# A change to a kernel

A Trainium2 kernel in raw Bass. Each change is traced through the code before it is run; then its result is given, and at the end why.

## The inputs

From the reference program:

~~~python
kernel_name = 'mk_seq_postln_d2_jaxref_r4_341c7e'
~~~

The reference program's inputs, by name, type and shape:

~~~text
L0_attn_x: float32 [4, 512, 512]
L0_attn_qk_w: float32 [512, 512]
L0_attn_vg_w: float32 [1024, 512]
L0_attn_o_w: float32 [512, 512]
L0_attn_a_w: float32 [16, 512]
L0_attn_b_w: float32 [16, 512]
L0_attn_b_bias: float32 [16]
L0_attn_beta_bias: float32 [16]
L0_attn_A_log: float32 [16]
L0_attn_dt_bias: float32 [16]
L0_attn_q_conv_w: float32 [256, 1, 4]
L0_attn_k_conv_w: float32 [256, 1, 4]
L0_attn_v_conv_w: float32 [512, 1, 4]
L0_ffn_gate_weight: float32 [8, 512]
L0_ffn_gate_up_weights: float32 [8, 704, 512]
L0_ffn_down_weights: float32 [8, 512, 352]
L0_ffn_shared_gate_up: float32 [1408, 512]
L0_ffn_shared_down: float32 [512, 704]
L1_attn_in_proj_w: float32 [2048, 512]
L1_attn_conv_w: float32 [1024, 4]
L1_attn_conv_b: float32 [1024]
L1_attn_x_proj_w: float32 [160, 1024]
L1_attn_dt_proj_w: float32 [1024, 128]
L1_attn_dt_proj_b: float32 [1024]
L1_attn_A_log: float32 [1024, 16]
L1_attn_D: float32 [1024]
L1_attn_out_proj_w: float32 [512, 1024]
L1_ffn_W_up: float32 [2048, 512]
L1_ffn_W_gate: float32 [2048, 512]
L1_ffn_W_down: float32 [512, 2048]
~~~

## The kernel

This version passes the check below. Parts that the changes do not touch are left out, as marked.

~~~python
from contextlib import ExitStack
import numpy as np
import concourse.bass as bass
from concourse import mybir
F32 = mybir.dt.float32
F32R = mybir.dt.float32r
U32 = mybir.dt.uint32
ALU = mybir.AluOpType
ACT = mybir.ActivationFunctionType
AX_X = mybir.AxisListType.X
ds = bass.ds
P = 128
B, T, D = 4, 512, 512
KT = D // P
NTOK = B * T
H, DK, DV = 16, 16, 32
CH = 16
NCH = T // CH
# ... lines 19 to 21 left out
NQKV = 8
NPROJ = 12
E, FE = 8, 352
# ... lines 25 to 32 left out
EPS_RMS = float(np.finfo(np.float32).eps)
# ... lines 34 to 42 left out
def build(nc, a, out):
    ctx = ExitStack()
    with ctx:
# ... lines 46 to 75 left out
        ar = sb("arena", [P, 47104])
        def view(at, size, pat=None, **kw):
            v = ar[:, at:at + size]
            return v.rearrange(pat, **kw) if pat else v
# ... lines 80 to 88 left out
        V = view(28672, 8192, "p (l c v) -> p l c v", l=TL, c=NCH)
        V16 = view(28672, 8192, "p (g n v) -> p g n v", g=HG, n=B * NCH)
# ... lines 91 to 99 left out
        PM = view(EX + 6144, 4096, "p (j l i) -> p j l i", j=CH, l=2 * TL)
        PT = view(12288, 4096, "p (j l i) -> p j l i", j=CH, l=2 * TL)
        ptmp = view(16384, 3600)
        KQX = view(EX, 4096, "p (s l w m) -> p s l w m", s=2, l=TL, w=2)
        KX, QX = KQX[:, :, :, 0], KQX[:, :, :, 1]
        TX = view(EX + 4096, 2048, "p (s l m) -> p s l m", s=2, l=TL)
        AX_ = view(EX + 6144, 2048, "p (s l m) -> p s l m", s=2, l=TL)
        KDX = view(EX + 8192, 2048, "p (s l m) -> p s l m", s=2, l=TL)
        tmpA = sb("tmpA", [P, 4, 512])
        dec = sb("dec", [P, 4, TL * NCH])
        bcol, nbg, gC, dcol = (dec[:, i].rearrange("p (l c) -> p l c", l=TL) for i in range(4))
        tA = tmpA[:].rearrange("p a t -> p (a t)")
        S = tA[:, 0:512].rearrange("p (s l v) -> p s l v", s=2, l=TL)
        R = tA[:, 512:1024].rearrange("p (s l v) -> p s l v", s=2, l=TL)
        Vn = tA[:, 1024:1536].rearrange("p (s l v) -> p s l v", s=2, l=TL)
        kst = tA[:, 1536:2048].rearrange("p (g w m) -> p g w m", g=HG, w=2)
        small = sb("small", [P, 64])
        cst = sb("cst", [P, a["cst"].shape[1]])
        c0 = [0]
        def const(n):
            c0[0] += n
            return cst[:, c0[0] - n:c0[0]]
# ... lines 122 to 128 stand in the diff
        dl16 = const(CH * CH).rearrange("p (j i) -> p j i", j=CH)
        iota8 = const(8)
        convw = const(NQKV * 4).rearrange("p (c j) -> p c j", c=NQKV)
        hp = const(4)
        wab = const(KT * 32).rearrange("p (k m) -> p k m", k=KT)
        gw = const(KT * E).rearrange("p (k e) -> p k e", k=KT)
        mamc = const(NDT * 6).rearrange("p (c j) -> p c j", c=NDT)
        mamd = const(NDT)
        malog = const(NDT * NS).rearrange("p (c n) -> p c n", c=NDT)
        epsc = sb("epsc", [P, 4])
        onesd = sb("onesd", [P, P])
        r_ix = sb("r_ix", [P, 4, 8], U32)
        dtb2 = sb("dtb2", [P, NDT])
        negA2 = sb("negA2", [P, NDT * NS])
        tsc = sb("tsc", [P, 24])
        negA = sb("negA", [H, 1])
        bb = sb("bb", [H, 1])
        psum = ctx.enter_context(nc.psum_tensor("psum", [P, 8, 512], F32))
        g_scr = scratch("g_scr", (B, P, 4 * T))
        v_tok = scratch("v_tok", (B, T, H * DV))
        o_fm = scratch("o_fm", (B, H * DV, T))
        m_scr = scratch("m_scr", (P, TL * T))
        t_scr = scratch("t_scr", (P, TL * T))
# ... lines 152 to 158 stand in the diff
        f_dh f_ds f_hh f_hl xh_ok xl_ok cl_ok tw_in th_ok tl_ok ab_ok sum_mm sc_ok tq_ok t_g t_u t_s
        t_up t_act t_dn ach2 dch2 dch3""".split()
        names += [f"f_gin{i}" for i in range(4)] + [f"f_din{i}" for i in range(4)] + ["cw_in0", "cw_in1"] + [f"bc_in{q}" for q in range(2)]
        names += [f"o_out{b}" for b in range(B)] + ["ol_in0", "ol_in1"]
        s = {n: sem(n) for n in names}
        lnsq = tmpA[:]
        lnstd = dec[:, 0:2].rearrange("p a t -> p (a t)")
        lnrs = dec[:, 2:4].rearrange("p a t -> p (a t)")
# ... lines 167 to 173 stand in the diff
        hs = view(32512, 1024, "p (s t) -> p s t", s=2)
        hu = view(33536, 1024, "p (s t) -> p s t", s=2)
        hc = view(34560, 1024, "p (s t) -> p s t", s=2)
        hm = view(35584, 1024, "p (s t) -> p s t", s=2)
        ha = view(36608, 1024, "p (s t) -> p s t", s=2)
        rt = view(37632, 256)
        r_e = rt[:, 0:32].rearrange("p (t e) -> p t e", t=4)
        r_top = rt[:, 32:64].rearrange("p (t e) -> p t e", t=4)
        r_ixf = rt[:, 64:96].rearrange("p (t e) -> p t e", t=4)
        r_m0 = rt[:, 96:128].rearrange("p (t e) -> p t e", t=4)
        r_m1 = rt[:, 128:160].rearrange("p (t e) -> p t e", t=4)
        r_sum = rt[:, 160:164]
        r_inv = rt[:, 164:168]
        r_lg = rt[:, 168:200].rearrange("p (t e) -> p t e", t=4)
        xpw = view(8192, NDT * (DTR + 2 * NS), "p (k m) -> p k m", k=NDT)
        dtw = view(9472, DI)
        cw = view(10496, 2048, "p (s w) -> p s w", s=2)
        xdt = view(12544, 512)
        bcs = view(13056, 512)
        xs = view(13568, 8192, "p (s c t) -> p s c t", s=2, c=NDT)
        dt = view(21760, 8192, "p (s c t) -> p s c t", s=2, c=NDT)
        du = view(29952, 4096, "p (c t) -> p c t", c=NDT)
        BC = view(34048, 4096, "p (r w n t) -> p r w n t", r=2, w=2, n=2)
        dB = view(38144, 4096, "p (s j t) -> p s j t", s=4, j=2)
        dA = view(42240, 2048, "p (s j t) -> p s j t", s=2, j=2)
        cacc = view(44288, 1024, "p (s t) -> p s t", s=2)
        spu = view(44288, 2048)
        spe = tmpA[:].rearrange("p c t -> p (c t)")
        tgu = [view(at, 4096, "p (c w m) -> p c w m", c=4, w=2) for at in GU_AT]
        tdn = [view(at, 4096, "p (c m) -> p c m", c=8) for at in DN_AT]
        tg = view(8192, 2048, "p (c m) -> p c m", c=4)
        ts = view(10240, 1024, "p (s t) -> p s t", s=2)
        tu = view(11264, 1024, "p (s t) -> p s t", s=2)
# ... lines 207 to 212 stand in the diff
            for b in range(B):
                u = b % 2
                if b >= 2:
                    sp.wait_ge(s["y_mm"], b - 1)
                sp.wait_ge(s[f"o_out{b}"], 16)
                sp.dma_start(ot[:, u], o_fm[b].rearrange("(k p) t -> p k t", p=P)).then_inc(s[f"ol_in{u}"], 16)
                sp.dma_start(gl[:, u].rearrange("p k t -> p (k t)"), g_scr[b]).then_inc(s[f"ol_in{u}"], 16)
                if b == 0:
                    sp.dma_start(wo, a["wo"]).then_inc(s["xl_in"], 16)
                    sp.dma_start(x, a["x"]).then_inc(s["xl_in"], 16)
            if STAGE == 1:
                sp.wait_ge(s["ln_done"], B)
                sp.dma_start(out, x).then_inc(s["out_done"], 16)
        def ln_act(act, q):
            square_act(act, q)
            root_act(act, q)
        def square_act(act, q):
            act.wait_ge(s["ln_c"], q + 1)
            nc.scalar.activation(lnsq, x[:, :, (q % B) * T:(q % B + 1) * T], ACT.Square).then_inc(s["ln_sq"], 1)
        def root_act(act, q):
            act.wait_ge(s["ln_var"], q + 1)
            nc.scalar.activation(lnstd, psum[:, 7], ACT.Sqrt, bias=epsc[:, 1:2]).then_inc(s["ln_std"], 1)
# ... lines 235 to 237 left out
        def center_dve(dve, q):
            v = nc.vector
            xb = x[:, :, (q % B) * T:(q % B + 1) * T]
            dve.wait_ge(s["ln_mean"], q + 1)
            v.tensor_tensor(xb, xb, psum[:, 7].unsqueeze(1).broadcast_to([P, KT, T]), ALU.subtract).then_inc(s["ln_c"], 1)
# ... lines 243 to 245 left out
        def root_inverse_dve(dve, q):
            dve.wait_ge(s["ln_std"], q + 1)
            nc.vector.reciprocal(lnrs, lnstd).then_inc(s["ln_c2"], 1)
        def apply_scale_dve(dve, q):
            xb = x[:, :, (q % B) * T:(q % B + 1) * T]
            dve.wait_ge(s["ln_c2"], q + 1)
            nc.vector.tensor_tensor(xb, xb, lnrs.unsqueeze(1).broadcast_to([P, KT, T]), ALU.mult).then_inc(s["ln_done"], 1)
# ... lines 253 to 255 left out
        def mean_pe(pe, q):
            mm = nc.tensor.matmul
            pe.wait_ge(s["x_ok"], q + 1)
            xb = x[:, :, (q % B) * T:(q % B + 1) * T]
            for k in range(KT):
                ins = mm(psum[:, 7], onesd[:], xb[:, k], start=(k == 0), stop=(k == KT - 1))
            ins.then_inc(s["ln_mean"], 1)
        def var_pe(pe, q):
            mm = nc.tensor.matmul
            pe.wait_ge(s["ln_sq"], q + 1)
            for k in range(KT):
                ins = mm(psum[:, 7], onesd[:], lnsq[:, k], start=(k == 0), stop=(k == KT - 1))
# ... lines 268 to 289 left out
        def scan_sync(sp):
            sp.wait_ge(s["y_mm"], 2 * B)
# ... lines 292 to 340 left out
        def moe_pool(pool):
# ... lines 342 to 345 left out
            with pool.Fori(0, B * NC0 // 2) as h:
                for u in range(2):
# ... lines 348 to 350 left out
                    nc.gpsimd.tensor_tensor(hm[:, u], hs[:, u], hu[:, u], ALU.mult).then_inc(s["f_m1"], 1)
# ... lines 352 to 354 left out
                    nc.gpsimd.tensor_tensor(ha[:, u], hm[:, u], hc[:, u], ALU.mult).then_inc(s["f_act"], 1)
        def scan_pool(pool):
            for b in range(B):
                for it in range(ITS):
# ... lines 359 to 362 left out
                    for q in range(4):
                        k, j = 4 * f + q, 4 * h + 2 * (q % 2)
                        pool.wait_ge(s["red_mm"], k + 1)
                        nc.gpsimd.tensor_tensor(dB[:, q], du[:, j:j + 2],
                                                BC[:, f % 2, 0, q // 2].unsqueeze(1).broadcast_to([P, 2, T]),
                                                ALU.mult).then_inc(s["db_ok"], 1)
        def ternary_pool(pool):
            pool.sem_inc(s["t_act"], 2)
            with pool.Fori(0, B * NC1 // 2) as h:
                for u in range(2):
# ... lines 373 to 376 left out
                    nc.gpsimd.tensor_tensor(ta[:, u], ts[:, u], tu[:, u], ALU.mult).then_inc(s["t_act"], 1)
# ... lines 378 to 385 left out
        def moe_act(act):
# ... lines 387 to 401 left out
            def round_x(b):
                if b >= 2:
                    act.wait_ge(s["y_mm"], B + b - 1)
# ... lines 405 to 420 left out
        def scan_act(act):
# ... lines 422 to 426 left out
            def first_tap(b, c):
# ... lines 428 to 432 left out
                nc.scalar.activation(cacc[:, c % 2], psum[:, 4 + c % 2], ACT.Identity, scale=mamc[:, c, 3:4],
                                     bias=mamc[:, c, 4:5]).then_inc(s["c_first"], 1)
# ... lines 435 to 447 left out
            def dt_in(b, c0):
                for c in (c0, c0 + 1):
                    act.wait_ge(s["dt_mm"], NDT * b + c + 1)
                    if b >= 2 and c == 0:
                        act.wait_ge(s["y_mm"], 2 * B + b - 1)
                    nc.scalar.activation(dt[:, b % 2, c], psum[:, 4 + c % 2], ACT.Identity, bias=dtb2[:, c:c + 1]).then_inc(s["dt_ok"], 1)
# ... lines 454 to 534 left out
        def ternary_act(act):
# ... lines 536 to 554 left out
            for b in range(B):
                act.wait_ge(s["y_mm"], 3 * B)
# ... lines 557 to 570 left out
        def route_dve(dve, b, ch):
# ... lines 572 to 579 left out
            io = iota8.unsqueeze(1).broadcast_to([P, 4, E])
# ... lines 581 to 585 left out
            ch.link(v.reciprocal(r_inv, r_sum))
            ch.link(v.tensor_tensor(r_m0, r_m0, r_e, ALU.mult))
            v.tensor_tensor(r_m1, r_m0, r_inv.unsqueeze(2).broadcast_to([P, 4, E]), ALU.mult).then_inc(s["rt_d"], 1)
# ... lines 589 to 594 left out
        def residual_only(dve, q):
            xb = x[:, :, (q % B) * T:(q % B + 1) * T]
            dve.wait_ge(s["y_mm"], q + 1)
            nc.vector.tensor_tensor(xb, xb, psum[:, 0:4], ALU.add).then_inc(s["x_ok"], 1)
# ... lines 599 to 645 left out
        def residual_dve(dve, q):
            xb = x[:, :, (q % B) * T:(q % B + 1) * T]
            dve.wait_ge(s["y_mm"], q + 1)
            nc.vector.tensor_tensor(xb, xb, psum[:, 0:4], ALU.add).then_inc(s["x_ok"], 1)
            dve.wait_ge(s["x_ok"], q + 1)
            ln_dve(dve, q)
        def scan_dve(dve):
# ... lines 653 to 656 left out
            def conv(b, c):
                dve.wait_ge(s["c_first"], NDT * b + c + 1)
                o, ps = cacc[:, c % 2], psum[:, 4 + c % 2]
                for j in (1, 2, 3):
                    ins = v.scalar_tensor_tensor(out=o[:, j:], in0=ps[:, 0:T - j], scalar=mamc[:, c, 3 - j:4 - j],
                                                 in1=o[:, j:], op0=ALU.mult, op1=ALU.add)
# ... lines 663 to 675 left out
            def times_dt(b, h):
                dve.wait_ge(s["sp_f"], 2 * b + h + 1)
                dve.wait_ge(s["c_sil"], NDT * b + 4 * h + 4)
                v.tensor_tensor(du[:, 4 * h:4 * h + 4], dt[:, b % 2, 4 * h:4 * h + 4], xs[:, b % 2, 4 * h:4 * h + 4],
                                ALU.mult).then_inc(s["du_ok"], 1)
            def scan(b, it, q):
# ... lines 682 to 684 left out
                for i in range(2):
                    v.tensor_tensor_scan(dB[:, q, i], dA[:, q % 2, i], dB[:, q, i], 0.0, ALU.mult, ALU.add).then_inc(s["sc"], 1)
                if k:
                    times_c(k - 1)
            def times_c(k):
# ... lines 690 to 693 left out
                v.tensor_tensor(dB[:, q], dB[:, q], BC[:, f % 2, 1, q // 2].unsqueeze(1).broadcast_to([P, 2, T]),
                                ALU.mult).then_inc(s["hc_ok"], 1)
            def gate(b, c):
                xc, yc = xs[:, b % 2, c], dt[:, b % 2, c]
                dve.wait_ge(s["ys_ok"], NDT * b + c + 1)
                v.scalar_tensor_tensor(out=yc, in0=xc, scalar=mamd[:, c:c + 1], in1=yc, op0=ALU.mult,
# ... lines 700 to 702 left out
                v.tensor_tensor(yc, yc, psum[:, 4 + c % 2], ALU.mult).then_inc(s["z_ok"], 1)
            def residual_tile(b, m):
# ... lines 705 to 707 left out
                else:
                    dve.wait_ge(s["y_mm"], 2 * B + b + 1)
                v.tensor_tensor(xb, xb, psum[:, OUT_BANK[m]], ALU.add).then_inc(s["res_ok" if m < 3 else "x_ok"], 1)
# ... lines 711 to 755 left out
        def ternary_dve(dve):
# ... lines 757 to 761 left out
            ch.link(v.tensor_scalar(mean, mean, D / (F1 * D), EPS_T, ALU.mult, ALU.add))
            ch.link(v.tensor_scalar(tsc[:, 15:18], mean, -1.0, None, ALU.mult))
            ch.link(v.tensor_scalar(tsc[:, 18:21], mean, 0.5, None, ALU.mult))
            ch.link(v.tensor_scalar(tsc[:, 21:24], mean, -0.5, None, ALU.mult))
# ... lines 766 to 787 left out
            def residual(b):
                q = 3 * B + b
                xb = x[:, :, b * T:(b + 1) * T]
                dve.wait_ge(s["y_mm"], q + 1)
                v.scalar_tensor_tensor(out=xb, in0=psum[:, 0:4], scalar=tsc[:, 17:18], in1=xb, op0=ALU.mult,
                                       op1=ALU.add).then_inc(s["x_ok"], 1)
# ... lines 794 to 808 left out
            dve.wait_ge(s["x_ok"], 4 * B)
# ... lines 810 to 824 left out
        def moe_pe(pe):
            mm = nc.tensor.matmul
            R = lambda v: v
            for b in range(B):
                def gate_up(n, u):
                    pe.wait_ge(s["f_gh"], n + 1)
                    for w, done, free in ((0, "f_g", "f_s"), (1, "f_u", "f_up")):
# ... lines 832 to 834 left out
                        for k in range(KT):
                            c = k * 256 + w * P
                            wh, wl = guh[:, u % 2, c:c + P], gul[:, u % 2, c:c + P]
                            mm(psum[:, 4 + w], wh, xh[:, b % 2, k], start=(k == 0), stop=False)
                            mm(psum[:, 4 + w], wh, xl[:, b % 2, k], start=False, stop=False)
                            ins = mm(psum[:, 4 + w], wl, xh[:, b % 2, k], start=False, stop=(k == KT - 1))
# ... lines 841 to 843 left out
                    mm(psum[:, 6], sel, cbh[0:E + 1, b], start=True, stop=False)
                    mm(psum[:, 6], sel, cbl[0:E + 1, b], start=False, stop=True).then_inc(s["f_c"], 1)
                def down(n, u, first=False, last=False):
                    pe.wait_ge(s["f_ds"], n + 5)
                    pe.wait_ge(s["f_hl"], n + 3)
                    for m in range(KT):
                        wh, wl = (v[:, u % 2, m * P:(m + 1) * P] for v in (dnh, dnl))
                        mm(psum[:, m], wh, hah[:, u % 2], start=first, stop=False)
                        mm(psum[:, m], wh, hal[:, u % 2], start=False, stop=False)
                        ins = mm(psum[:, m], wl, hah[:, u % 2], start=False, stop=last)
# ... lines 854 to 858 left out
                for i in range(PEEL):
                    n = NC0 * b + i
                    gate_up(n, i % 4)
                    if i == 1:
                        pe.wait_ge(s["x_ok"], B + b)
# ... lines 864 to 875 left out
                pe.drain().then_inc(s["y_mm"], 1)
            ln_pe(pe, 2 * B - 1)
        def scan_pe(pe):
            mm = nc.tensor.matmul
            pe.wait_ge(s["xw_in"], 32)
            def proj(kind, b, c, bank, done):
                n = slot_of(kind, b) + c // 2
                pe.wait_ge(s[f"cw_in{n % 2}"], 16 * (n // 2 + 1))
                for k in range(KT):
                    at = ((c % 2) * KT + k) * P
                    ins = mm(psum[:, bank], cw[:, n % 2, at:at + P], x[:, k, b * T:(b + 1) * T], start=(k == 0), stop=(k == KT - 1))
# ... lines 887 to 901 left out
            def bc_part(b, h):
                if h == 0:
# ... lines 904 to 906 left out
                    if b >= 3:
                        pe.wait_ge(s["x_ok"], 2 * B + b - 2)
                for k in range(4 * h, 4 * h + 4):
                    ins = mm(psum[0:2 * NS, 6], xpw[:, k, DTR:], xs[:, b % 2, k], start=(k == 0), stop=(k == NDT - 1))
                if h:
                    ins.then_inc(s["xp_mm"], 1)
            def xdt_part(b, h):
                if h == 0:
                    pe.wait_ge(s["xd_ok"], 2 * b + 1)
                for k in range(4 * h, 4 * h + 4):
                    ins = mm(psum[:, 6], xpw[:, k, 0:DTR], xs[:, b % 2, k], start=(k == 0), stop=(k == NDT - 1))
                if h:
                    ins.then_inc(s["xp_mm"], 1)
            def dt_tiles(b, c0):
# ... lines 921 to 924 left out
                for c in (c0, c0 + 1):
                    pe.wait_ge(s["dt_ok"], NDT * b + c + 1)
                    mm(psum[:, 4 + c % 2], dtw[:, c * P:(c + 1) * P], xdt, start=True, stop=True).then_inc(s["dt_mm"], 1)
            def sums(b, it, q):
# ... lines 929 to 933 left out
                for i in range(2):
                    ins = mm(psum[:, 2 * (q % 2) + i], ident, dB[:, q, i], start=(n == 0), stop=(n == NS - 1))
# ... lines 936 to 942 left out
            def output(b, m, h):
# ... lines 944 to 955 left out
                for k in range(4 * h, 4 * h + 4):
                    ins = mm(psum[:, OUT_BANK[m]], cw[:, n % 2, k * P:(k + 1) * P], dt[:, b % 2, k],
                             start=(k == 0), stop=(k == NDT - 1))
                if h:
                    ins.then_inc(s["cw_used"], 1)
                    pe.drain().then_inc(s["out_mm" if m < 3 else "y_mm"], 1)
# ... lines 962 to 1002 left out
        def ternary_pe(pe):
            mm = nc.tensor.matmul
            pe.wait_ge(s["x_ok"], 3 * B)
            pe.wait_ge(s["ab_ok"], 12)
            mm(psum[:, 7, 0:12], onesd[:], tsc[:, 0:12], start=True, stop=True).then_inc(s["sum_mm"], 1)
# ... lines 1008 to 1010 left out
            for b in range(B):
                pe.wait_ge(s["xl_ok"], B + b + 1)
                def down(c):
# ... lines 1014 to 1016 left out
                    for m in range(KT):
                        w = qdn[c // 8][:, c % 8, m * P:(m + 1) * P]
                        mm(psum[:, m], w, tah[c % 4], start=(c == 0), stop=False)
                        ins = mm(psum[:, m], w, tal[c % 4], start=False, stop=(c == NC1 - 1))
                    ins.then_inc(s["t_dn"], 1)
                for c in range(NC1):
# ... lines 1023 to 1025 left out
                    for w, done, free in ((0, "t_g", "t_s"), (1, "t_u", "t_up")):
                        pe.wait_ge(s[free], n + 1)
                        for k in range(KT):
                            wt = qgu[c // 4][:, c % 4, w, k * P:(k + 1) * P]
                            mm(psum[:, 4 + w], wt, txh[:, k], start=(k == 0), stop=False)
                            ins = mm(psum[:, 4 + w], wt, txl[:, k], start=False, stop=(k == KT - 1))
                        ins.then_inc(s[done], 1)
                    if c == 2:
                        pe.wait_ge(s["x_ok"], 3 * B + b)
# ... lines 1035 to 1042 left out
                pe.drain().then_inc(s["y_mm"], 1)
            ln_pe(pe, 4 * B - 1)
        @block.sync
        def _(sp):
# ... lines 1047 to 1057 left out
            for hg in range(HG):
                for h in range(8):
                    c = (hg * 8 + h) * DV
                    sp.dma_start(V16[16 * h:16 * h + 16, hg],
                                 v_tok[:, :, c:c + DV].rearrange("b (n j) v -> j (b n) v", j=CH)
# ... lines 1063 to 1078 left out
            sp.dma_start(MT.rearrange("p l t -> p (l t)"), t_scr).then_inc(s["t_in"], 16)
            sp.wait_ge(s["o_ok"], 2 + NCH)
# ... lines 1081 to 1085 left out
            if STAGE >= 4:
                ternary_sync(sp)
            sp.wait_ge(s["out_done"], 64 if STAGE == 4 else 16)
        @block.gpsimd
        def _(pool):
            ch = Chain(pool, s["pch"])
            nc.gpsimd.memset(epsc[:, 0:1], EPS_L2).then_inc(s["ini"], 1)
            nc.gpsimd.memset(epsc[:, 1:2], EPS_LN).then_inc(s["ini"], 1)
            nc.gpsimd.memset(epsc[:, 2:3], EPS_RMS).then_inc(s["ini"], 1)
            nc.gpsimd.memset(onesd[:], 1.0 / D).then_inc(s["ini"], 1)
            pool.wait_ge(s["consts"], 16)
            pool.wait_ge(s["bc_used"], 4 + 4 * B)
            pool.wait_ge(s["qs_ok"], NQKV * B)
            pool.wait_ge(s["g_out"], 16 * B)
            pool.wait_ge(s["vt_out"], 16 * B)
            def expand(dst, src, i, done):
                nc.gpsimd.tensor_tensor(dst.rearrange("p l (h j) -> p l h j", h=8),
                                        src[:, :, ds(i * CH, CH)].unsqueeze(2).broadcast_to([P, TL, 8, CH]),
                                        bmask.unsqueeze(1).unsqueeze(3).broadcast_to([P, TL, 8, CH]),
                                        ALU.mult).then_inc(done, 1)
            with pool.Fori(0, NCH // 2) as half:
                for u in range(2):
# ... lines 1108 to 1114 stand in the diff
                    pool.wait_ge(s["kt_mm"], c + u + 1)
                    expand(KX[:, u], KQ[:, 0], c + u, s["kx2_ok"])
                    expand(QX[:, u], QT, c + u, s["qx_ok"])
            for b in range(B):
                u = b % 2
                pool.wait_ge(s[f"ol_in{u}"], 32 * (b // 2 + 1))
                nc.gpsimd.tensor_tensor(gl[:, u], gl[:, u], ot[:, u], ALU.mult).then_inc(s["og_ok"], 1)
            if STAGE >= 2:
                moe_pool(pool)
            if STAGE >= 3:
                scan_pool(pool)
            if STAGE >= 4:
                ternary_pool(pool)
        @block.scalar
        def _(act):
            ch = Chain(act, s["ach"])
            act.wait_ge(s["ini"], 4)
            act.sem_inc(s["o_ok"], 2)
            act.wait_ge(s["consts"], 16)
            act.sem_inc(s["g_free"], 2)
            ch.link(nc.scalar.activation(small[0:H, 0:1], hp[0:H, 3:4], ACT.Exp))
            ch.link(nc.scalar.mul(negA[:], small[0:H, 0:1], -1.0))
            ch.link(nc.scalar.activation(bb[:], hp[0:H, 1:2], ACT.Identity, bias=hp[0:H, 2:3]))
            rw = rows[0:H]
            gt = [gst[0:H, i] for i in range(4)]
            for b in range(B):
                for c in range(NQKV + 1):
                    if c < NQKV:
# ... lines 1143 to 1145 left out
                        nc.scalar.activation(acc[:, c % 2], psum[:, 6 + c % 2], ACT.Identity,
                                             scale=convw[:, c, 3:4]).then_inc(s["first_ok"], 1)
                    if c == 2:
# ... lines 1149 to 1152 left out
                        ch.link(nc.scalar.activation(rw[:, 1], psum[0:H, 3], ACT.Sigmoid, bias=bb[:]))
                        ch.link(nc.scalar.activation(gt[0], psum[0:H, 2], ACT.Identity, bias=hp[0:H, 0:1]))
# ... lines 1155 to 1171 left out
                    if c == 6:
                        act.wait_ge(s["nrm_mm"], b + 1)
                        if b:
                            act.wait_ge(s["ab_used"], 2 + 2 * b)
                        nc.scalar.activation(tmpA[0:64, 3], psum[0:64, 0], ACT.Sqrt, bias=epsc[0:64, 0:1]).then_inc(s["std_ok"], 1)
                for i in range(4):
                    act.wait_ge(s["g_mm"], 8 * b + i + 1)
                    nc.scalar.activation(gst[:, i], psum[:, 4 + i % 2], ACT.Silu).then_inc(s["g_free"], 1)
                if b:
                    act.wait_ge(s["vt_out"], 16 * b)
                for i in range(4):
                    act.wait_ge(s["g_mm"], 8 * b + 4 + i + 1)
                    nc.scalar.copy(vtok[:, :, i * P:(i + 1) * P],
                                   psum[:, 4 + i % 2].rearrange("p (t c) -> p t c", t=4)).then_inc(s["g_free"], 1)
            with act.Fori(0, NCH // 2) as half:
                for u in range(2):
                    c = 2 * half
                    act.wait_ge(s["ks_mm"], c + u + 1)
                    act.wait_ge(s["o_ok"], c + u + 2)
                    nc.scalar.copy(kst, psum[:, 2 * u:2 * u + 2, 0:2 * P].rearrange("p g (w m) -> p g w m", w=2)).then_inc(s["kst_ok"], 1)
                    act.wait_ge(s["tr_mm"], c + u + 1)
                    nc.scalar.copy(Vn[:, u], psum[:, 6, 256:512].rearrange("p (l v) -> p l v", l=TL)).then_inc(s["vn_ok"], 1)
# ... lines 1194 to 1207 stand in the diff
                if b + 1 < B:
                    o_square(b + 1)
                    o_root(b + 1)
                if b:
                    route_exp(act, b - 1)
                square_act(act, b)
                if b:
                    route_out(act, b - 1)
                root_act(act, b)
            route_exp(act, B - 1)
            route_out(act, B - 1)
            if STAGE >= 2:
                moe_act(act)
            if STAGE >= 3:
                scan_act(act)
            if STAGE >= 4:
                ternary_act(act)
        @block.vector
        def _(dve):
            ch = Chain(dve, s["dch"])
            v = nc.vector
            gt = [gst[0:H, i] for i in range(4)]
# ... lines 1230 to 1239 left out
            for b in range(B):
                for c in range(NQKV):
# ... lines 1242 to 1244 left out
                    for j in (1, 2, 3):
                        ins = v.scalar_tensor_tensor(out=o[:, j:], in0=ps[:, 0:T - j], scalar=convw[:, c, 3 - j:4 - j],
                                                     in1=o[:, j:], op0=ALU.mult, op1=ALU.add)
# ... lines 1248 to 1255 left out
                    if c == 2:
# ... lines 1257 to 1260 left out
                        ch.link(v.tensor_scalar(rows[0:H, 1], rows[0:H, 1], 2.0, None, ALU.mult))
                    if c == 5:
                        dve.wait_ge(s["std_ok"], b + 1)
                        v.reciprocal(tmpA[0:64, 2], tmpA[0:64, 3]).then_inc(s["rinv_ok"], 1)
                for i in range(4):
                    dve.wait_ge(s["bc_mm"], 4 * b + i + 1)
                    dst = KQ[:, 1 - i // 2, (i % 2) * B + b]
                    v.scalar_tensor_tensor(out=dst, in0=qks[:, i], scalar=SCALE if i < 2 else 1.0,
                                           in1=psum[:, (i + 1) % 2], op0=ALU.mult, op1=ALU.mult).then_inc(s["bc_used"], 1)
                dve.wait_ge(s["bc_used"], 4 + 4 * (b + 1))
                for hg in range(HG):
# ... lines 1272 to 1275 left out
                    ch.link(v.tensor_tensor(a0, pa, smask, ALU.mult))
                    ch.link(v.tensor_tensor(a1, pa, a0, ALU.subtract))
                    ch.link(v.tensor_tensor_scan(LT[:, l], a0, delta, 0.0, ALU.mult, ALU.add))
                    ch.link(v.tensor_tensor_scan(gm, a0, a1, 0.0, ALU.mult, ALU.add))
                    ch.link(v.tensor_tensor(QT[:, l], KQ[:, 1, l], gm, ALU.mult))
                    ch.link(v.tensor_tensor(t3, gm, delta, ALU.mult))
                    c3 = "p (c i) -> p c i"
                    ch.link(v.tensor_reduce(nbg[:, l], t3.rearrange(c3, i=CH), AX_X, ALU.add))
                    ch.link(v.tensor_tensor(t3, pb, delta, ALU.mult))
                    ch.link(v.tensor_reduce(bcol[:, l], t3.rearrange(c3, i=CH), AX_X, ALU.add))
                    ch.link(v.scalar_tensor_tensor(out=nbg[:, l], in0=nbg[:, l], scalar=-1.0, in1=bcol[:, l],
                                                   op0=ALU.mult, op1=ALU.mult))
                    ch.link(v.tensor_tensor(LTB[:, l], LT[:, l], delta, ALU.subtract))
                    ch.link(v.tensor_copy(gC[:, l], gm.rearrange(c3, i=CH)[:, :, CH - 1]))
                    ch.link(v.tensor_copy(dcol[:, l], LT[:, l].rearrange(c3, i=CH)[:, :, CH - 1]))
                    v.tensor_tensor(LTB[:, l], LTB[:, l], pb, ALU.mult).then_inc(s["ab_used"], 1)
            dve.wait_ge(s["ab_used"], 2 + 2 * B)
            with dve.Fori(0, NCH // 2) as half:
                for u in range(2):
                    c = 2 * half
                    dve.wait_ge(s["g1_mm"], 2 + c + u + 1)
                    g = psum[:, u, 0:256].rearrange("p (l i) -> p l i", l=TL)
                    v.tensor_tensor(MT[:, :, ds((c + u) * CH, CH)], g[:, :, 0:CH], LTB[:, :, ds((c + u) * CH, CH)], ALU.mult)
                    v.tensor_tensor(AT[:, :, ds((c + u) * CH, CH)], g[:, :, CH:2 * CH], LT[:, :, ds((c + u) * CH, CH)],
                                    ALU.mult).then_inc(s["g_ev"], 1)
            dve.wait_ge(s["v_in"], 256)
            ch.link(v.tensor_tensor(V, V, bcol.unsqueeze(3).broadcast_to([P, TL, NCH, DV]), ALU.mult))
            dve.wait_ge(s["g_out"], 16 * B)
            dve.wait_ge(s["vt_out"], 16 * B)
            ch.link(v.tensor_copy(PT, dl16.unsqueeze(2).broadcast_to([P, CH, 2 * TL, CH])))
            dve.wait_ge(s["m_in"], 256)
            for i in range(1, CH):
                t = ptmp[:, 0:2 * TL * i * i].rearrange("p (l j m) -> p l j m", l=2 * TL, j=i)
                ch.link(v.tensor_tensor(t, PT[:, 0:i, :, 0:i].rearrange("p j l m -> p l j m"),
                                        PM[:, 0:i, :, i].rearrange("p m l -> p l m").unsqueeze(2).broadcast_to([P, 2 * TL, i, i]),
                                        ALU.mult))
                ch.link(v.tensor_reduce(PT[:, 0:i, :, i].rearrange("p j l -> p l j"), t, AX_X, ALU.add, negate=True))
            dve.sem_inc(s["pt_ok"], 1)
            dve.wait_ge(s["t_in"], 16)
            def expand(dst, src, i, done):
                v.tensor_tensor(dst.rearrange("p l (h j) -> p l h j", h=8),
                                src[:, :, ds(i * CH, CH)].unsqueeze(2).broadcast_to([P, TL, 8, CH]),
                                bmask.unsqueeze(1).unsqueeze(3).broadcast_to([P, TL, 8, CH]), ALU.mult).then_inc(done, 1)
            v.memset(S[:, 0], 0.0).then_inc(s["s_ok"], 1)
            with dve.Fori(0, NCH // 2) as half:
                for u in range(2):
                    c = 2 * half
                    i = c + u
                    dve.wait_ge(s["o_mm"], i + 1)
                    expand(TX[:, u], MT, i, s["tx_ok"])
                    expand(AX_[:, u], AT, i, s["ax_ok"])
                    dve.wait_ge(s["kst_mm"], i + 1)
                    p1 = psum[:, 6, 0:256].rearrange("p (l v) -> p l v", l=TL)
                    v.tensor_tensor(R[:, u], p1, nbg[:, :, ds(i, 1)].broadcast_to([P, TL, DV]), ALU.mult).then_inc(s["dvx"], 1)
                    dve.wait_ge(s["dvx"], 2 * i + 1)
                    v.tensor_tensor(R[:, u], R[:, u], V[:, :, ds(i, 1), :].rearrange("p l o v -> p l (o v)"), ALU.add).then_inc(s["r_ok"], 1)
                    dve.wait_ge(s["kt_mm"], 2 + i + 1)
                    v.tensor_tensor(KDX[:, u], psum[:, 4:6].rearrange("p s (l m) -> p (s l) m", m=P),
                                    dcol[:, :, ds(i, 1)].broadcast_to([P, TL, P]), ALU.mult).then_inc(s["kdx_ok"], 1)
                    dve.wait_ge(s["s_ok"], i + 1)
                    v.tensor_tensor(S[:, 1 - u], S[:, u], gC[:, :, ds(i, 1)].broadcast_to([P, TL, DV]), ALU.mult).then_inc(s["dvx"], 1)
                    dve.wait_ge(s["dvx"], 2 * i + 2)
                    dve.wait_ge(s["st_mm"], i + 1)
                    v.tensor_tensor(S[:, 1 - u], S[:, 1 - u], psum[:, 7, 0:256].rearrange("p (l v) -> p l v", l=TL),
                                    ALU.add).then_inc(s["s_ok"], 1)
                    dve.wait_ge(s["o_mm"], 2 + i + 1)
                    v.tensor_tensor(O[:, :, :, ds(i * CH, CH)], kst[:, :, 1].rearrange("p g (h i) -> p g h i", h=8),
# ... lines 1343 to 1353 stand in the diff
                    gated(b + 1)
                if b == 0:
                    dve.wait_ge(s["xl_in"], 32)
                residual_only(dve, b)
                if b:
                    route_dve(dve, b - 1, ch)
                center_dve(dve, b)
                if b:
                    route_rest(dve, b - 1)
                scale_dve(dve, b)
            route_dve(dve, B - 1, ch)
            route_rest(dve, B - 1)
            if STAGE >= 2:
                moe_dve(dve)
            if STAGE >= 3:
                scan_dve(dve)
            if STAGE >= 4:
                ternary_dve(dve)
        @block.tensor
        def _(pe):
            mm = nc.tensor.matmul
            pe.wait_ge(s["consts"], 16)
            pe.wait_ge(s["wload"], 48)
            pe.sem_inc(s["g1_mm"], 2)
            pe.sem_inc(s["o_mm"], 2)
# ... lines 1379 to 1385 left out
            for b in range(B):
                pe.wait_ge(s["xload"], 64)
                xb = xin[:, :, b * T:(b + 1) * T]
                def proj(c, bank, done):
                    for k in range(KT):
                        ins = mm(psum[:, bank], wproj[:, c, k], xb[:, k], start=(k == 0), stop=(k == KT - 1))
                    ins.then_inc(done, 1)
                def spread(hg):
# ... lines 1394 to 1397 left out
                    mm(psum[:, 2], selkT[0:H, hg], rows[0:H, 0], start=True, stop=True)
                    mm(psum[:, 3], selkT[0:H, hg], rows[0:H, 1], start=True, stop=True).then_inc(s["ab_mm"], 1)
                for c in range(NQKV):
                    pe.wait_ge(s["conv_ok"], NQKV * b + c + 1)
                    proj(c, 6 + c % 2, s["conv_mm"])
                    if c == 1:
                        pe.wait_ge(s["ab_used"], 2 + 2 * b)
                        for w in range(2):
                            for k in range(KT):
                                ins = mm(psum[0:H, 2 + w], wab[:, k, w * H:(w + 1) * H], xb[:, k], start=(k == 0), stop=(k == KT - 1))
                        ins.then_inc(s["gt_mm"], 1)
                    if c == 5:
                        pe.wait_ge(s["sq_ok"], b + 1)
                        pe.wait_ge(s["bc_used"], 4 + 4 * b)
                        for i in range(4):
                            ins = mm(psum[32 * (i // 2):32 * (i // 2) + 32, 0], selk[:, i % 2], sq[:, i], start=(i % 2 == 0), stop=(i % 2 == 1))
                        ins.then_inc(s["nrm_mm"], 1)
                pe.wait_ge(s["rinv_ok"], b + 1)
                for i in range(4):
# ... lines 1417 to 1419 left out
                    mm(psum[:, (i + 1) % 2], selkT[r:r + 32, i % 2], tmpA[r:r + 32, 2], start=True, stop=True).then_inc(s["bc_mm"], 1)
# ... lines 1421 to 1432 left out
            with pe.Fori(0, NCH // 2) as half:
                for u in range(2):
# ... lines 1435 to 1437 left out
                    for l in range(TL):
                        ins = mm(psum[:, u, l * 32:(l + 1) * 32], KX[:, u, l], KQ[:, :, l, ds((c + u) * CH, CH)], start=True, stop=True)
                    ins.then_inc(s["g1_mm"], 1)
            with pe.Fori(0, NCH // 2) as half:
                for u in range(2):
# ... lines 1443 to 1446 left out
                    pe.wait_ge(s["o_ok"], i + 1)
                    pe.wait_ge(s["s_ok"], i + 1)
                    for l in range(TL):
                        q = DV * (l % B)
                        ins = mm(psum[q:q + DV, 2 * u + l // B, 0:2 * P], S[:, u, l], KQX[:, u, l].rearrange("p w m -> p (w m)"),
# ... lines 1452 to 1459 left out
                    pe.wait_ge(s["kst_ok"], i + 1)
                    pe.wait_ge(s["o_ok"], i + 2)
                    for g in range(HG):
                        ins = nc.tensor.transpose(psum[:, 6, g * P:(g + 1) * P], kst[:, g, 0], ident)
                    ins.then_inc(s["kst_mm"], 1)
                    keys_t(range(4, TL)).then_inc(s["kt_mm"], 1)
                    pe.wait_ge(s["r_ok"], i + 1)
                    pe.wait_ge(s["tx_ok"], i + 1)
                    for l in range(TL):
                        ins = mm(psum[:, 6, 256 + l * DV:256 + (l + 1) * DV], TX[:, u, l], R[:, u, l], start=True, stop=True)
                    ins.then_inc(s["tr_mm"], 1)
                    pe.wait_ge(s["vn_ok"], i + 1)
                    pe.wait_ge(s["kdx_ok"], 1 + i + 1)
                    for l in range(TL):
                        ins = mm(psum[:, 7, l * DV:(l + 1) * DV], KDX[:, u, l], Vn[:, u, l], start=True, stop=True)
                    ins.then_inc(s["st_mm"], 1)
                    pe.wait_ge(s["ax_ok"], i + 1)
                    for l in range(TL):
                        q = DV * (l % B)
                        ins = mm(psum[q:q + DV, 6, l // B * P:(l // B + 1) * P], Vn[:, u, l], AX_[:, u, l], start=True, stop=True)
                    ins.then_inc(s["o_mm"], 1)
            def mean_squares(b):
# ... lines 1482 to 1492 stand in the diff
                pe.wait_ge(s["on2"], 4 * (b + 1))
                pe.wait_ge(s["xl_in"], 32)
                if b:
                    pe.wait_ge(s["x_ok"], b)
                for m in range(KT):
# ... lines 1498 to 1503 stand in the diff
                if b:
                    weights_pe(pe, b - 1)
                var_pe(pe, b)
            logits_pe(pe, B - 1)
            weights_pe(pe, B - 1)
            if STAGE >= 2:
                moe_pe(pe)
            if STAGE >= 3:
                scan_pe(pe)
            if STAGE >= 4:
                ternary_pe(pe)
def kernel(**inp):
    import concourse.bacc as bacc
    from concourse.bass_utils import run_bass_kernel_spmd as run
    g = {k: np.asarray(v) for k, v in inp.items()}
    f = np.float32
    def tiles(w):
        r, c = w.shape
        return np.ascontiguousarray(w.reshape(r // P, P, c // P, P).transpose(3, 0, 2, 1))
    def lhs(w):
        return np.ascontiguousarray(w.T.reshape(w.shape[1] // P, P, w.shape[0]).transpose(1, 0, 2))
    def flat(v):
        return v.reshape(P, -1)
    p = np.arange(P)
    tok = np.arange(T)
    selk = np.zeros((P, 2, 32), f)
    selkT = np.zeros((P, 2, P), f)
    for c in range(2):
        for h in range(8):
            selk[16 * h:16 * h + 16, c, 8 * c + h] = 1
# ... lines 1534 to 1540 stand in the diff
    iota8 = np.broadcast_to(np.arange(E, dtype=f), (P, E))
    conv = np.concatenate([g["L0_attn_q_conv_w"], g["L0_attn_k_conv_w"], g["L0_attn_v_conv_w"]])[:, 0]
    convw = conv.reshape(NQKV, P, 4).transpose(1, 0, 2)
    hp = np.zeros((P, 4), f)
    for i, n in enumerate(("L0_attn_dt_bias", "L0_attn_b_bias", "L0_attn_beta_bias", "L0_attn_A_log")):
        hp[:H, i] = g[n]
    mamc = np.concatenate([g["L1_attn_conv_w"], g["L1_attn_conv_b"][:, None], g["L1_attn_dt_proj_b"][:, None]],
                          axis=1).reshape(NDT, P, 6).transpose(1, 0, 2)
# ... lines 1549 to 1558 stand in the diff
    }
    gu_w = g["L0_ffn_gate_up_weights"]
    sh = g["L0_ffn_shared_gate_up"]
    fs = sh.shape[0] // 2
    rows_all = NC0 * P
    gate = np.zeros((rows_all, D), f)
    up = np.zeros((rows_all, D), f)
    down = np.zeros((rows_all, D), f)
    gate[:E * FE] = gu_w[:, :FE].reshape(E * FE, D)
    up[:E * FE] = gu_w[:, FE:].reshape(E * FE, D)
    down[:E * FE] = g["L0_ffn_down_weights"].transpose(0, 2, 1).reshape(E * FE, D)
    gate[E * FE:E * FE + fs] = sh[:fs]
    up[E * FE:E * FE + fs] = sh[fs:]
    down[E * FE:E * FE + fs] = g["L0_ffn_shared_down"].T
    def gate_up(gt, upw, n):
        t = np.stack([gt.reshape(n, P, KT, P), upw.reshape(n, P, KT, P)])
        return t.transpose(1, 4, 3, 0, 2)
    gu0 = np.zeros((NC0, P, GUW), f)
    gu0[:, :, :2 * D] = gate_up(gate, up, NC0).reshape(NC0, P, 2 * D)
    own = np.minimum(np.arange(rows_all) // FE, E).reshape(NC0, P)
    for e in range(E + 1):
        gu0[:, e, 2 * D:] = own == e
    wu, wg, wd = g["L1_ffn_W_up"], g["L1_ffn_W_gate"], g["L1_ffn_W_down"]
    gu1 = np.stack([wu.reshape(NC1, P, KT, P), wg.reshape(NC1, P, KT, P)]).transpose(4, 1, 0, 3, 2).reshape(P, -1)
    dn1 = np.ascontiguousarray(wd.T).reshape(NC1, P, D).transpose(1, 0, 2).reshape(P, -1)
    arrays.update({
        "gu0": gu0,
        "dn0": down.reshape(NC0, P, D),
        "inw": tiles(g["L1_attn_in_proj_w"]).reshape(P, 8, 1024),
        "outw": lhs(g["L1_attn_out_proj_w"]).reshape(P, NDT, KT, P).transpose(0, 2, 1, 3).reshape(P, KT, 1024),
        "xpw": lhs(g["L1_attn_x_proj_w"]),
        "dtw": lhs(g["L1_attn_dt_proj_w"]).reshape(P, DI),
# ... lines 1591 to 1594 left out
    arrays = {n: np.ascontiguousarray(v) for n, v in arrays.items()}
    aps = {n: nc.dram_tensor(f"in_{n}", v.shape, mybir.dt.from_np(v.dtype), kind="ExternalInput").ap()
# ... lines 1597 to 1601 left out
    return np.ascontiguousarray(y.transpose(2, 1, 0)).reshape(B, T, D)
~~~

## The check

Each version is built for the chip and then run in the instruction-level simulator with its race detector on. The run must end, and the outputs must be finite and agree with the reference within bounds. A version can fail by a data race, a semaphore race, a deadlock, NaN or inf, wrong values, a read of memory that it has not written, or a refusal by the build. The simulator fills memory that was never written with NaN and refuses most reads of bytes that still belong to an earlier tile.

## Change 1, to the kernel above

~~~diff
--- before.py
+++ after.py
@@ -122,7 +122,7 @@
         ident = const(P)
         selk = const(2 * 32).rearrange("p (c h) -> p c h", c=2)
         selkT = const(2 * P).rearrange("p (c m) -> p c m", c=2)
-        bones = const(P)
+        headsum = const(KT * H).rearrange("p (k h) -> p k h", k=KT)
         delta = const(T)
         smask = const(T)
         bmask = const(8)
@@ -152,7 +152,7 @@
         names = """consts xload wload conv_mm first_ok conv_ok qs_ok g_mm g_free g_out vt_out ab_mm gt_mm gt_a gt_d
         gt_row sq_ok nrm_mm std_ok rinv_ok bc_mm bc_used ab_used dch ach pch ini kx_ok g1_mm g_ev m_out
         m_in t_out t_in v_in pt_ok kx2_ok qx_ok tx_ok ax_ok kt_mm kdx_ok ks_mm r_ok tr_mm vn_ok st_mm
-        s_ok o_mm o_ok osq_ok ostd_ok og_ok ms_mm kst_ok kst_mm xl_in on2 orv y_mm x_ok ln_mean ln_c
+        s_ok o_mm o_ok osq_ok ostd_ok og_ok ms_mm kst_ok kst_mm xl_in on2 orv hr_in obc_mm y_mm x_ok ln_mean ln_c
         ln_c2 ln_sq ln_var ln_std ln_done out_done dvx lg_mm rt_d rt_a rt_mm cb_ok ci f_du f_g f_u f_c
         f_s f_up f_cb f_m1 f_act xw_in cw_used c_mm c_first c_ok c_sil xp_mm xd_ok bc_out dt_mm dt_ok
         sp_a sp_d sp_f du_ok out_mm res_ok da_ok db_ok sc hc_ok red_mm ys_ok y_ok z_mm z_ok f_gh f_gs
@@ -167,7 +167,8 @@
         ot = view(37888, 4096, "p (s k t) -> p s k t", s=2, k=KT)
         gl = view(41984, 4096, "p (s k t) -> p s k t", s=2, k=KT)
         osq = view(34560, 2048, "p (k t) -> p k t", k=KT)
-        ostd = view(20480, 2048, "p (k t) -> p k t", k=KT)
+        ostd = view(20480, T)
+        headrow = view(20480 + T, KT * P, "p (k m) -> p k m", k=KT)
         wo = view(23808, 2048, "p (k m) -> p k m", k=KT)
         gu = view(25856, 4 * GUW, "p (s w) -> p s w", s=4)
         dn = view(30464, 4 * D, "p (s w) -> p s w", s=4)
@@ -207,6 +208,7 @@
         ta = view(12288, 1024, "p (s t) -> p s t", s=2)
         bc_scr = scratch("bc_scr", (B, 2 * NS, T))
         def attn_post_sync(sp):
+            sp.dma_start(headrow[0:H].rearrange("p k m -> p (k m)"), a["headrow"]).then_inc(s["hr_in"], 16)
             for b in range(B):
                 sp.dma_start(o_fm[b].rearrange("(g v) t -> v g t", v=DV),
                              O[DV * b:DV * b + DV].rearrange("p g h t -> p (g h) t")).then_inc(s[f"o_out{b}"], 16)
@@ -1108,7 +1110,6 @@
                     c = 2 * half
                     pool.wait_ge(s["g1_mm"], c + u + 1)
                     expand(KX[:, u], KQ[:, 0], c + u, s["kx_ok"])
-            pool.wait_ge(s["t_in"], 16)
             with pool.Fori(0, NCH // 2) as half:
                 for u in range(2):
                     c = 2 * half
@@ -1194,14 +1195,13 @@
             def o_square(b):
                 act.wait_ge(s[f"ol_in{b % 2}"], 32 * (b // 2 + 1))
                 if b:
-                    act.wait_ge(s["ms_mm"], 4 * b)
+                    act.wait_ge(s["ms_mm"], b)
                 nc.scalar.activation(osq, ot[:, b % 2], ACT.Square).then_inc(s["osq_ok"], 1)
             def o_root(b):
                 if b:
-                    act.wait_ge(s["on2"], 4 * b)
-                for j in range(4):
-                    act.wait_ge(s["ms_mm"], 4 * b + j + 1)
-                    nc.scalar.activation(ostd[:, j], psum[:, 4 + j % 2], ACT.Sqrt, bias=epsc[:, 2:3]).then_inc(s["ostd_ok"], 1)
+                    act.wait_ge(s["on2"], KT * b)
+                act.wait_ge(s["ms_mm"], b + 1)
+                nc.scalar.activation(ostd[0:H], psum[0:H, 4], ACT.Sqrt, bias=epsc[0:H, 2:3]).then_inc(s["ostd_ok"], 1)
             o_square(0)
             o_root(0)
             for b in range(B):
@@ -1343,11 +1343,11 @@
                                     psum[:, 6, 0:256].rearrange("p (g h i) -> p g h i", g=HG, h=8), ALU.add).then_inc(s["o_ok"], 1)
             def gated(b):
                 dve.wait_ge(s["og_ok"], b + 1)
-                for j in range(4):
-                    dve.wait_ge(s["ostd_ok"], 4 * b + j + 1)
-                    v.reciprocal(ostd[:, j], ostd[:, j]).then_inc(s["orv"], 1)
-                    dve.wait_ge(s["orv"], 4 * b + j + 1)
-                    v.tensor_tensor(ot[:, b % 2, j], ostd[:, j], gl[:, b % 2, j], ALU.mult).then_inc(s["on2"], 1)
+                dve.wait_ge(s["ostd_ok"], b + 1)
+                v.reciprocal(ostd[0:H], ostd[0:H]).then_inc(s["orv"], 1)
+                for j in range(KT):
+                    dve.wait_ge(s["obc_mm"], KT * b + j + 1)
+                    v.tensor_tensor(ot[:, b % 2, j], psum[:, 4 + (j + 1) % 2], gl[:, b % 2, j], ALU.mult).then_inc(s["on2"], 1)
             gated(0)
             for b in range(B):
                 if b + 1 < B:
@@ -1482,11 +1482,21 @@
                 pe.wait_ge(s["osq_ok"], b + 1)
                 if b == 0:
                     pe.wait_ge(s["kdx_ok"], 1 + NCH)
-                for j in range(4):
-                    if 4 * b + j >= 2:
-                        pe.wait_ge(s["ostd_ok"], 4 * b + j - 1)
-                    mm(psum[:, 4 + j % 2], bones, osq[:, j], start=True, stop=True).then_inc(s["ms_mm"], 1)
+                if b:
+                    pe.wait_ge(s["on2"], KT * b)
+                for j in range(KT):
+                    ins = mm(psum[0:H, 4], headsum[:, j], osq[:, j], start=(j == 0), stop=(j == KT - 1))
+                ins.then_inc(s["ms_mm"], 1)
+            def spread_inverse(b):
+                pe.wait_ge(s["orv"], b + 1)
+                if b == 0:
+                    pe.wait_ge(s["hr_in"], 16)
+                for j in range(KT):
+                    if j >= 2:
+                        pe.wait_ge(s["on2"], KT * b + j - 1)
+                    mm(psum[:, 4 + (j + 1) % 2], headrow[0:H, j], ostd[0:H], start=True, stop=True).then_inc(s["obc_mm"], 1)
             mean_squares(0)
+            spread_inverse(0)
             for b in range(B):
                 if b + 1 < B:
                     mean_squares(b + 1)
@@ -1498,6 +1508,8 @@
                     for k in range(KT):
                         ins = mm(psum[:, m], wo[:, k, m * P:(m + 1) * P], ot[:, b % 2, k], start=(k == 0), stop=(k == KT - 1))
                 ins.then_inc(s["y_mm"], 1)
+                if b + 1 < B:
+                    spread_inverse(b + 1)
                 if b:
                     logits_pe(pe, b - 1)
                 mean_pe(pe, b)
@@ -1534,7 +1546,12 @@
             for r in (0, 32):
                 selkT[r + 8 * c + h, c, 16 * h:16 * h + 16] = 1
     delta = (p[:, None] % CH == tok[None] % CH).astype(f)
-    bones = (p[:, None] // DV == p[None] // DV).astype(f) * f(1 / DV)
+    headsum = np.zeros((P, KT, H), f)
+    headrow = np.zeros((H, KT, P), f)
+    for k in range(KT):
+        for m in range(P):
+            headsum[m, k, (k * P + m) // DV] = 1 / DV
+            headrow[(k * P + m) // DV, k, m] = 1
     smask = np.broadcast_to((tok % CH != 0).astype(f), (P, T))
     bmask = (p[:, None] // CH == np.arange(8)[None]).astype(f)
     dl16 = np.broadcast_to(np.eye(CH, dtype=f).reshape(1, -1), (P, CH * CH))
@@ -1549,10 +1566,11 @@
     mamd = g["L1_attn_D"].reshape(NDT, P).T
     malog = g["L1_attn_A_log"].reshape(NDT, P, NS).transpose(1, 0, 2)
     cst = np.concatenate([flat(np.ascontiguousarray(v)) for v in (
-        np.eye(P, dtype=f), selk, selkT, bones, delta, smask, bmask, dl16, iota8, convw, hp,
+        np.eye(P, dtype=f), selk, selkT, headsum, delta, smask, bmask, dl16, iota8, convw, hp,
         lhs(np.concatenate([g["L0_attn_a_w"], g["L0_attn_b_w"]])), lhs(g["L0_ffn_gate_weight"]), mamc, mamd, malog)], axis=1)
     arrays = {
         "cst": cst,
+        "headrow": headrow.reshape(H, KT * P),
         "x": lhs(g["L0_attn_x"].reshape(NTOK, D)),
         "wproj": tiles(np.concatenate([g["L0_attn_qk_w"], g["L0_attn_vg_w"]])),
         "wo": lhs(g["L0_attn_o_w"]),
~~~

### Trace

1. Hunks in order.
 - `bones` (128 columns) becomes `headsum` (KT*H = 64 columns) in `cst`.
 - Names `hr_in` and `obc_mm` are added.
 - `ostd` shrinks to 20480..20992; `headrow` takes 20992..21504 (KT*P = 512 columns).
 - `attn_post_sync` gains a DMA of `a["headrow"]`, 16 rows, incrementing `hr_in`.
 - Pool: `pool.wait_ge(s["t_in"], 16)` is removed between its two expand loops; buffers `KX`, `QX`.
 - `o_square`/`o_root`: `ms_mm` counts per b; one root of `psum[0:H, 4]`.
 - `gated`: one reciprocal, then four products out of PSUM banks 5, 4, 5, 4.
 - PE: four accumulating matmuls into `psum[0:H, 4]`; new `spread_inverse` on banks 5, 4, 5, 4, called once before the loop and then in it.
 - Host: `headsum`, `headrow` arrays; `cst` list.

2. Host tables and shapes. `headsum[m, k, (k*P+m)//DV] = 1/32` with k up to 3 gives heads 0..15, so H = 16 fits. The stationary operand [128, 16] with moving [128, 512] gives 16 output partitions from 0 and 512 fp32, one bank. `headrow[0:H, j]` is [16, 128] against `ostd[0:H]` [16, 512], giving [128, 512]. `const(KT * H)` sits where `bones` sat and the concatenation has `headsum` in the same place, so later constants line up. Row (k*P+m)//32 copies that head's inverse to feature m of tile k. The arithmetic matches the old mean over 32 rows of one head.

3. `ms_mm`, `ostd_ok`, `orv`, `on2`, `obc_mm` counts.
 For b = 0: `ms_mm` 1, `ostd_ok` 1, `orv` 1, then `obc_mm` and `on2` reach 4. Act waits `ms_mm` >= 1; DVE waits `ostd_ok` >= 1; PE waits `orv` >= 1 and `hr_in` >= 16; DVE's j-th product waits `obc_mm` >= j+1. In b = 2, the waits are 3, 3, 3, and `on2` >= 8 before bank 4 is written. In b = 3 the last product waits `obc_mm` >= 16. Each count is supplied exactly.

4. Banks. Can `spread_inverse` overwrite a bank being read? j = 0 writes bank 5; its previous reader was the j = 2 product of the previous b, and PE's `mean_squares(b)` waited `on2` >= 4b. j = 1 writes bank 4, whose reader was Act's root; `orv` follows `ostd_ok`, so that read has ended. j = 2 waits `on2` >= 4b+1, the bank 5 read; j = 3 waits 4b+2, the bank 4 read. DVE reading bank 5 while PE writes bank 4 is two banks, which the Trainium skill's PSUM page allows. These banks close. Banks used by `logits_pe` and `weights_pe` are in lines left out.

5. SBUF reuse. `osq` for b is rewritten after `ms_mm` >= b, when all four of the previous group's matmuls have completed. `ostd` for b is rewritten after `on2` >= 4b, which follows all spread matmuls of b-1. The reciprocal is in place after `ostd_ok`, and PE alone consumes it behind `orv`; dropping DVE's own `orv` wait leaves no DVE reader of `ostd`. `ot[:, b % 2, j]` is overwritten after Act squared it, through `osq_ok`, `ms_mm` and `ostd_ok`, and after pool read it, through `og_ok`. These close.

6. `headrow` arrival. SP waits `o_ok` >= 2 + NCH at a printed line before the post-attention part, so chunk work has finished. The DMA is the only incrementer of `hr_in` in print, and 16 is its full count, which the Trainium skill's DMA page gives as the landing point. Some other users of 20992..21504 are in lines left out.

7. Does the moved order deadlock? In trip b, PE runs `mean_squares(b+1)`, the output matmuls (`on2` >= 4(b+1)), then `spread_inverse(b+1)`. DVE in the same trip begins with `gated(b+1)`, needing Act's `o_root(b+1)`, which comes at the head of Act's trip b. Act needs `ms_mm` b+2, already issued by PE at the head of its trip. Output matmuls need `x_ok` b, which DVE gave in trip b-1. The `ot` load for b = 2 needs `y_mm` 1, PE's trip 0, before PE's trip 1 needs it. No cycle appears.

8. The removed `t_in` wait. What did it order? Pool's first loop writes `expand(KX[:, u], KQ[:, 0], c + u, s["kx_ok"])`, and PE's first loop reads `KX[:, u, l]` as the stationary operand and then increments `g1_mm`. Pool's second loop writes the same `KX[:, u]` again, with `kx2_ok`, behind `pool.wait_ge(s["kt_mm"], c + u + 1)` only.
 First loop counts: `pe.sem_inc(s["g1_mm"], 2)` starts the count at 2, so trip i waits for PE groups up to i-2. At i = 31 pool waits `g1_mm` >= 32, which is groups 0..29. Groups 30 (slot 0) and 31 (slot 1) are not covered.

9. Does `kt_mm` >= 1 cover group 30? PE's second loop increments `kt_mm` once per trip at the printed line, `keys_t(range(4, TL)).then_inc(s["kt_mm"], 1)`. DVE's trip i waits `kt_mm` >= 2 + i + 1, at i = 31 the value 34, while 32 trips supply 32. So two increments come from outside the loop, the same head start as `g1_mm` and `o_mm`; the place is in a line left out. No line lies between PE's first loop's last `g1_mm` increment and its second loop, so on PE the two come before the first loop. The pool's waits agree: trip 31 asks 32, two slots ahead of PE.
 Thus `kt_mm` >= 1 and >= 2 are met before PE has finished groups 30 and 31.

10. Following pool: after its i = 31 expand it goes straight to trip 0 of the second loop and writes `KX[:, 0]`. PE group 30 reads `KX[:, 0]`, and nothing waited on by pool follows that read. Trip 1 writes `KX[:, 1]` against group 31, which must itself wait for the expand just before. That group reads after the `kx_ok` of i = 31, while pool needs only its `KX[:, 0]` and `QX[:, 0]` expands before overwriting slot 1.
 Formerly `t_in` closed this: `t_scr` is reloaded into `MT` after DVE built the triangular inverse from the evacuated groups, `g_ev` after `g1_mm`, so all 32 groups were finished. Could another line on pool hold it? The print shows the whole stretch between the loops and both waits; none does.

11. Ranking. The new normalisation closes on its printed waits. The removed wait leaves a write of `KX` by pool unordered with PE's last two groups of reads; this needs no particular data. If timing lets the write land early, MT would be wrong as well, but the unordered pair comes first. The residual doubt is where the head start of `kt_mm` is given, as that line is left out. The forecast is a data race on `KX`.

Verdict before the run: it fails with a data race (chance of passing: 14 in 100).

### Result

The version failed with a data race.

~~~text
RaceCondition: Single-core race (core 0)
WRITE(arena) without proper synchronization with prior op READ(arena) which is PE instruction #577, but this WRITE is only synchronized with PE instructions through #576.
Prior Instruction I-8663 :  PE Matmult out=[dt.float32@psum_set:[[4096, 128], [1, 32]]] in=[dt.float32@arena_set:R[PE_tmp_8661][[47104, 128], [4096, 2], [1, 16]], dt.float32@arena_set+36864:[[47104, 128], [1, 128]]] start_tensor_calc=True stop_tensor_calc=True tile_size=(128, 128) tile_position=(0, 0) 
Current Instruction I-786 :  PL TensorTensor out=[dt.float32@arena_set+36864:[[47104, 128], [256, 8], [1, 128]]] in=[dt.float32@arena_set:R[Pool_tmp_791][[47104, 128], [512, 8], [0, 8], [1, 16]], dt.float32@cst_set+1536:[[2188, 128], [0, 8], [1, 8], [0, 16]]] op=AluOpType.mult  update:S[kx2_ok]++1
~~~

## Trying a fix

Steps 8 to 10 found this: Pool's I-786 with `kx2_ok` writes arena+36864, `KX[:, 0]`, ordered only through PE #576, while I-8663, PE #577, reads it into PSUM bank 0. The removed `t_in` wait is the fault; restoring it keeps the proven order before both `KX` and `QX` expands.

~~~diff
--- before.py
+++ after.py
@@ -1111,4 +1111,5 @@
                     pool.wait_ge(s["g1_mm"], c + u + 1)
                     expand(KX[:, u], KQ[:, 0], c + u, s["kx_ok"])
+            pool.wait_ge(s["t_in"], 16)
             with pool.Fori(0, NCH // 2) as half:
                 for u in range(2):
~~~

The count 16 on `t_in` follows DVE's evacuation of all 32 groups, so every PE read of `KX` precedes Pool's second loop. The passing version held the same wait, hence no new deadlock. What the first fault may have hidden is in the normalisation: `headrow` at 20992..21504 and banks 4 and 5 against left-out users. Their printed waits close, so a pass is likely. Chance of passing: 90 in 100.

The patched version passed the check.

The run confirms that the restored wait closes the race and that no second fault shows; the patched version was not run on a chip. The patch puts back the wait that the change removed. It cures the fault, but it also orders Pool after the triangular inverse, which PE's first-loop reads do not need: those reads would be covered by a wait for `g1_mm` of at least `2 + NCH`. The forecast's "every PE read of `KX`" is too wide: the second loop of PE reads `KQX` after these expands. Its `t_in` chain passes through left-out lines.

## Why change 1 failed

The rule that decides the case is that a write has to be ordered after the other engine's last read of the same bytes. It comes from the check's race detector, and the Trainium skill's architecture page calls unsynchronised access by independent engines a real hazard, so a chip is exposed too. Before the change, the `t_in` transfer protected both slots, likely through DVE's waits on all 32 groups.

The trace in hindsight. The forecast of a data race on `KX` was right. Steps 8 to 10 decided it, and they hold.

Step 9 inferred the early `kt_mm` increments from the 34 that DVE waits for against the 32 that the loop supplies; their place is left out, and the message settles that `kt_mm` gives no cover. Step 10's chain to `t_in` passes through left-out transfers, and the `kx_ok` wait on PE that it relies on is not printed. Step 6 also rests on left-out users of its columns.

The patched version keeps the new normalisation, so the simulator objects to nothing in what steps 2 to 7 examined. The slot 1 write that step 10 raised is covered by the same restored wait.

To carry over. When a wait between two loops that write the same buffers is deleted, subtract the semaphore's initial credit from the last wait of the first loop and check that the other engine's final reads are covered before the second loop writes.
